# A change to a kernel

A Trainium2 kernel in raw Bass. Each change is traced through the code before it is run; then its result is given, and at the end why.

## The inputs

From the reference program:

~~~python
kernel_name = 'mk_seq_postln_d1_jaxref_r4_c0add1'
_drawn_inputs = setup_inputs
def setup_inputs(seed: int=0):
    np.random.seed(seed)
    _w = jnp.asarray
    def _L0_attn_setup():
        import jax, jax.numpy as jnp
        import numpy as np
        HIDDEN = 256
        STATE = 16
        BATCH = 4
        SEQ = 1024
        LN_EPS = 1e-05
        key = jax.random.key(seed)
        k_x, k_a, k_b, k_c, k_d = jax.random.split(key, 5)
        x = jax.random.normal(k_x, (BATCH, SEQ, HIDDEN), dtype=jnp.float32)
        A = jax.random.normal(k_a, (STATE, STATE), dtype=jnp.float32) * 0.1
        B = jax.random.normal(k_b, (STATE, HIDDEN), dtype=jnp.float32) * 0.1
        C = jax.random.normal(k_c, (HIDDEN, STATE), dtype=jnp.float32) * 0.1
        D = jax.random.normal(k_d, (HIDDEN, HIDDEN), dtype=jnp.float32) * 0.1
        gamma = jnp.ones((HIDDEN,), dtype=jnp.float32)
        beta = jnp.zeros((HIDDEN,), dtype=jnp.float32)
        return {'x': x, 'A': A, 'B': B, 'C': C, 'D': D, 'gamma': gamma, 'beta': beta}
    _L0_attn_in = _L0_attn_setup()
    def _L0_ffn_setup():
        import jax, jax.numpy as jnp
        import numpy as np
        BLOCK = 16
        _GRID = jnp.array([0.0, 0.5, 1.0, 1.5, 2.0, 3.0, 4.0, 6.0], dtype=jnp.float32)
        _MID = jnp.array([0.25, 0.75, 1.25, 1.75, 2.5, 3.5, 5.0], dtype=jnp.float32)
        def fp4_quant_dequant(x):
            shape = x.shape
            xb = x.reshape(shape[:-1] + (shape[-1] // BLOCK, BLOCK))
            scale = jnp.max(jnp.abs(xb), axis=-1, keepdims=True) / 6.0
            scale = jnp.maximum(scale, jnp.float32(1e-12))
            xn = xb / scale
            idx = jnp.searchsorted(_MID, jnp.abs(xn))
            q = _GRID[idx] * jnp.sign(xn) * scale
            return q.reshape(shape)
        def fp4_linear(x, w):
            xq = fp4_quant_dequant(x)
            wq = fp4_quant_dequant(w)
            return jnp.einsum('bsk,nk->bsn', xq, wq)
        key = jax.random.key(seed)
        k1, k2, k3, k4 = jax.random.split(key, 4)
        H, I = (256, 704)
        x = jax.random.normal(k1, (4, 1024, H), dtype=jnp.float32)
        w_gate = jax.random.normal(k2, (I, H), dtype=jnp.float32) * 0.02
        w_up = jax.random.normal(k3, (I, H), dtype=jnp.float32) * 0.02
        w_down = jax.random.normal(k4, (H, I), dtype=jnp.float32) * 0.02
        return {'x': x, 'w_gate': w_gate, 'w_up': w_up, 'w_down': w_down}
    _L0_ffn_in = _L0_ffn_setup()
    _d = {'L0_attn_x': _L0_attn_in['x'], 'L0_attn_A': _L0_attn_in['A'], 'L0_attn_B': _L0_attn_in['B'], 'L0_attn_C': _L0_attn_in['C'], 'L0_attn_D': _L0_attn_in['D'], 'L0_attn_gamma': _L0_attn_in['gamma'], 'L0_attn_beta': _L0_attn_in['beta'], 'L0_ffn_w_gate': _L0_ffn_in['w_gate'], 'L0_ffn_w_up': _L0_ffn_in['w_up'], 'L0_ffn_w_down': _L0_ffn_in['w_down']}
    _x0 = _d['L0_attn_x']
    _d['L0_attn_x'] = jax.random.normal(jax.random.fold_in(jax.random.key(seed), 1), (4, 2048, 256), dtype=_x0.dtype)
    del _x0
    return _d
def setup_inputs(seed=0):
    import zlib
    import numpy as np
    out = dict(_drawn_inputs(seed))
    spreads = {'L0_attn_gamma': (1.0, 0.2), 'L0_attn_beta': (0.0, 0.1)}
    factors = {}
    for name, (base, spread) in spreads.items():
        noise = np.random.default_rng([zlib.crc32(name.encode()), seed]).standard_normal(out[name].shape)
        drawn = base * np.exp(spread * noise) if base else spread * noise
        out[name] = jnp.asarray(drawn.astype(out[name].dtype))
    for name, factor in factors.items():
        out[name] = (out[name] * factor).astype(out[name].dtype)
    return out
~~~

## The kernel

This version passes the check below. Parts that the changes do not touch are left out, as marked.

~~~python
from contextlib import ExitStack
import concourse.bass as bass
from concourse import mybir
F32 = mybir.dt.float32
F32R = mybir.dt.float32r
ALU = mybir.AluOpType
ACT = mybir.ActivationFunctionType
AX_X = mybir.AxisListType.X
P = 128
CHUNK = 8
SUPER = 8
BLOCK = 16
# ... lines 13 to 18 left out
def ssm_fp4_ffn(nc, x, A, B, C, D, gamma, beta, w_gate, w_up, w_down, out):
    BATCH, SEQ, H = x.shape
    N = A.shape[0]
    FF = w_gate.shape[0]
    KH = H // P
    HALVES = BATCH * SEQ // (P * CHUNK)
    TILES = HALVES * CHUNK
    CHUNKS = BATCH * SEQ // CHUNK
    CPB = SEQ // CHUNK
# ... lines 28 to 33 left out
    PAIRS = CHUNKS // 512
    BPP = BATCH // PAIRS
    HB = H // BLOCK
    FB = FF // BLOCK
    FH = FF // 2
    GU = 2 * FF
    KD = [(0, 128), (128, 128), (256, 128), (384, 128), (512, 96), (608, 96)]
    KDA = 4
    NKD = len(KD)
    assert CHUNK * N == P and SUPER == CHUNK and SUPERS == P and H == 2 * P and FF == 704 and PAIRS == 2 and 2 * GU // P == 22
    WG_ROWS = GU // P
    W_COLS = WG_ROWS * H + KH * FF
    W_PIECES = [(0, 3 * H), (3 * H, 3 * H), (6 * H, 3 * H), (9 * H, 2 * H),
                (WG_ROWS * H, FF), (WG_ROWS * H + FF, FF)]
    W_GROUPS = [(0, "gu", 0, 2), (1, "gu", 2, 2), (1, "gu", 4, 2), (2, "gu", 6, 2), (2, "gu", 8, 1),
                (3, "gu", 9, 2), (4, "dA", 0, 0), (4, "dB", 0, 0), (5, "dA", 1, 0), (5, "dB", 1, 0)]
    STATES_AFTER = {11: 0, 19: 1}
    GROUPS_FROM = max(STATES_AFTER)
# ... lines 52 to 59 stand in the diff
            return ctx.enter_context(nc.sbuf_tensor(name, shape, dt))
        def bank(name):
            return ctx.enter_context(nc.psum_tensor(name, [P, 512], F32))
        def sem(name):
            return ctx.enter_context(nc.semaphore(name))
        ident = sb("ident", [P, P])
        negIdent = sb("negIdent", [P, P], F32R)
# ... lines 67 to 70 left out
        dT = sb("dT", [P, KH, H])
        cStack = sb("cStack", [3 * N, H], F32R)
        wguHi = sb("wguHi", [P, KH, GU], F32R)
        wguLo = sb("wguLo", [P, KH, GU], F32R)
        wdHi = sb("wdHi", [P, NKD, H], F32R)
        wdLo = sb("wdLo", [P, NKD, H], F32R)
        xT = sb("xT", [P, CHUNK, KH, CHUNKS])
        statesHi = sb("statesHi", [P, CHUNKS], F32R)
        statesLo = sb("statesLo", [P, CHUNKS], F32R)
        dRaw = sb("dRaw", [P, KH, H])
        cRaw = sb("cRaw", [P, KH, N])
        aRaw = sb("aRaw", [N, N])
        bRaw = sb("bRaw", [N, H])
        csum = sb("csum", [P, 4])
        power = sb("power", [N, 2 * SQUARES, N])
        qRev = sb("qRev", [N, CHUNK + 1, N])
        gPad = sb("gPad", [P, KH, 2 * P - N])
# ... lines 88 to 102 left out
        hx = view(2 * FF).rearrange("p (b k) -> p b k", b=2)
        hm = view(2 * FF).rearrange("p (b k) -> p b k", b=2)
        silu = view(2 * FF).rearrange("p (b k) -> p b k", b=2)
        x1 = view(CHUNK * H).rearrange("p (b k) -> p b k", b=CHUNK)
        xq = view(2 * H).rearrange("p (b k) -> p b k", b=2)
        xm = view(2 * H).rearrange("p (b k) -> p b k", b=2)
        x1p = view(RING * H).rearrange("p (b k) -> p b k", b=RING)
        xb = view(RING * H).rearrange("p (b k) -> p b k", b=RING)
        junk = view(H)
        xtHi = sb("xtHi", [P, 2, KH, P], F32R)
        xtLo = sb("xtLo", [P, 2, KH, P], F32R)
        htHi = sb("htHi", [P, 2, NKD, P], F32R)
        htLo = sb("htLo", [P, 2, NKD, P], F32R)
        xtTile = sb("xtTile", [P, RING, KH, P])
        stTile = sb("stTile", [3 * N, RING, P], F32R)
        qPad = htHi[:, :, 0:SUPER // 2, :].bitcast(F32)
        cHi = xtHi[0:N, 0, :, :].rearrange("p c k -> p (c k)")
        cLo = xtLo[0:N, 0, :, :].rearrange("p c k -> p (c k)")
        xTile = view(RING * H).rearrange("p (b k) -> p b k", b=RING)
        outTile = view(RING * H).rearrange("p (b k) -> p b k", b=RING)
        ms1 = sb("ms1", [P, CHUNK]); ve1t = sb("ve1t", [P, CHUNK]); rs1 = sb("rs1", [P, CHUNK])
        sum2 = sb("sum2", [P, CHUNK]); nm2t = sb("nm2t", [P, CHUNK]); ss2 = sb("ss2", [P, CHUNK])
        ve2t = sb("ve2t", [P, CHUNK]); rs2 = sb("rs2", [P, CHUNK])
        sum3 = sb("sum3", [P, CHUNK]); nm3t = sb("nm3t", [P, CHUNK]); ss3 = sb("ss3", [P, CHUNK])
        ve3t = sb("ve3t", [P, CHUNK]); rs3 = sb("rs3", [P, CHUNK])
        xAm = sb("xAm", [P, 4, HB]); xSc = sb("xSc", [P, 4, HB]); xRc = sb("xRc", [P, 4, HB])
# ... lines 129 to 141 stand in the diff
        s_const = sem("s_const"); s_qpad0 = sem("s_qpad0"); s_qpad = sem("s_qpad"); s_cstack = sem("s_cstack")
        s_dT = sem("s_dT"); s_dDone = sem("s_dDone")
        s_pw = sem("s_pw"); s_pwc = sem("s_pwc"); s_g = sem("s_g"); s_gc = sem("s_gc")
        s_xt = sem("s_xt"); s_xtc = sem("s_xtc")
        s_loc = sem("s_loc"); s_last = sem("s_last"); s_neg = sem("s_neg")
        s_link = [sem("s_link0"), sem("s_link1")]; s_linkc = [sem("s_linkc0"), sem("s_linkc1")]
        s_st_ps = sem("s_st_ps"); s_sthi = sem("s_sthi"); s_states = sem("s_states")
# ... lines 149 to 153 left out
        s_y = sem("s_y"); s_sq1 = sem("s_sq1"); s_ve1 = sem("s_ve1"); s_pow1 = sem("s_pow1")
        s_u = sem("s_u"); s_xb = sem("s_xb"); s_x1p = sem("s_x1p")
        s_nm2 = sem("s_nm2"); s_sq2 = sem("s_sq2"); s_ve2 = sem("s_ve2"); s_pow2 = sem("s_pow2")
        s_x1 = sem("s_x1"); s_amx = sem("s_amx"); s_xnx = sem("s_xnx"); s_mx = sem("s_mx")
        s_gx = sem("s_gx"); s_qx = sem("s_qx"); s_tx = sem("s_tx"); s_xhi = sem("s_xhi"); s_xlo = sem("s_xlo")
        s_gate = [sem("s_gate0"), sem("s_gate1")]; s_up = [sem("s_up0"), sem("s_up1")]
        s_silu = [sem("s_silu0"), sem("s_silu1")]; s_h = [sem("s_h0"), sem("s_h1")]
        s_amh = sem("s_amh"); s_xnh = sem("s_xnh"); s_mh = sem("s_mh"); s_gh = sem("s_gh"); s_qh = sem("s_qh")
        s_ta = sem("s_ta"); s_tb = sem("s_tb"); s_hia = sem("s_hia"); s_hib = sem("s_hib")
        s_loa = sem("s_loa"); s_lob = sem("s_lob"); s_dn = sem("s_dn")
        s_r = sem("s_r"); s_nm3 = sem("s_nm3"); s_sq3 = sem("s_sq3"); s_ve3 = sem("s_ve3")
        s_pow3 = sem("s_pow3"); s_out = sem("s_out")
        s_sub = sem("s_sub"); s_xam = sem("s_xam"); s_xsc = sem("s_xsc"); s_xsum = sem("s_xsum")
# ... lines 167 to 177 left out
        def run(eng, ops, after={}):
            last = max(lag for _, lag in ops)
            def step(h, i, inside):
                for op, lag in ops:
                    if inside or 0 <= CHUNK * h + i - lag < TILES:
                        op(h, i - lag)
            for h in range(PEELED):
                for i in range(CHUNK):
                    step(h, i, False)
                    for extra in after.get(CHUNK * h + i, ()):
                        extra()
            with eng.Fori(PEELED, HALVES) as h:
                for i in range(CHUNK):
                    step(h, i, True)
            for i in range(last):
                step(HALVES, i, False)
        def done(h, m):
            return h * CHUNK + (m + 1)
        def done_dma(h, m):
            return h * (16 * CHUNK // RING) + 16 * (m // RING + 1)
        def w_target(g, low):
            _, what, k, n = W_GROUPS[g]
            src = wbanks[g % 3]
            if what == "gu":
                dst = (wguLo if low else wguHi)[:, :, k * P:(k + n) * P].rearrange("p c (r k) -> p r c k", k=P)
                return dst, src[:, 0:n * KH * P].rearrange("p (r c k) -> p r c k", r=n, c=KH)
# ... lines 204 to 207 left out
        def as_f32(ap):
            return ap.bitcast(F32)
        SPP = SUPERS // PAIRS
# ... lines 211 to 217 left out
        def _(sp):
# ... lines 219 to 237 left out
            sp.dma_start(wg[0:part, full, :], w_gate[full * P:FF, :]).then_inc(s_wload[1], 16)
            sp.dma_start(wg[part:P, full, :], w_up[0:P - part, :]).then_inc(s_wload[1], 16)
            load_x(2)
            sp.dma_start(wg[:, full + 1:WG_ROWS, :],
                         w_up[P - part:FF, :].rearrange("(r p) k -> p r k", p=P)).then_inc(s_wload[2], 16)
# ... lines 243 to 248 left out
            for q, part_ in enumerate((cHi, cLo, cHi)):
                sp.dma_start(as_f32(cStack[N * q:N * q + N, :]), as_f32(part_)).then_inc(s_cstack, 16)
            sp.wait_ge(s_qpad0, 1)
            sp.wait_ge(s_gc, KH)
# ... lines 253 to 258 left out
            def load_columns(h, m):
                j, r = m % CHUNK, m % RING
                cols = bass.ds((h + m // CHUNK) * P, P)
                sp.dma_start(xtTile[:, r, :, :], xT[:, j, :, cols]).then_inc(s_ld[r], 16)
            def load_states(h, m):
                j, r = m % CHUNK, m % RING
                cols = bass.ds((h + m // CHUNK) * P, P)
                rows = slice(N * (CHUNK - 1 - j), N * (CHUNK - j))
                for q, part_ in enumerate((statesHi, statesHi, statesLo)):
                    sp.dma_start(as_f32(stTile[N * q:N * q + N, r, :]), as_f32(part_[rows, cols])).then_inc(s_ld[r], 16)
# ... lines 269 to 271 left out
            sp.wait_ge(s_states, 1)
# ... lines 273 to 275 left out
            def load(h, m):
                j, r = m % CHUNK, m % RING
                tile = h * CHUNK + m
                if not isinstance(tile, int) or tile >= RING:
                    sp.wait_ge(s_y, done(h, m - RING))
                    sp.wait_ge(s_xb, done(h, m - RING))
                    load_columns(h, m)
                if isinstance(tile, int) and tile == PEELED * CHUNK - 1:
                    sp.wait_ge(s_states, PAIRS)
# ... lines 285 to 292 left out
            for r in range(RING):
                sp.wait_ge(s_st[r], 16 * TILES // RING)
        @block.gpsimd
        def _(pool):
            nc.gpsimd.memset(ident[:, :], 0.0).then_inc(s_const, 1)
# ... lines 298 to 303 left out
            nc.gpsimd.affine_select(out=ident[:, :], in_=ident[:, :], compare_op=ALU.not_equal, fill=1.0,
# ... lines 305 to 325 left out
            def add_beta(h, m):
                r = m % RING
                pool.wait_ge(s_ldx[r], done_dma(h, m))
                nc.gpsimd.tensor_tensor(xb[:, r, :], xTile[:, r, :], beta_b[:, :], ALU.add).then_inc(s_xb, 1)
            def rstd(src, dst, ready, signal):
                def op(h, m):
                    j = m % CHUNK
                    pool.wait_ge(ready, done(h, m))
                    nc.gpsimd.tensor_tensor(dst[:, j:j + 1], src[:, j:j + 1], neg_half[:, :], ALU.pow).then_inc(signal, 1)
                return op
            def x_norm(h, m):
                pool.wait_ge(s_amx, done(h, m))
                nc.gpsimd.tensor_tensor(blocks(xq[:, m % 2, :]), blocks(x1[:, m % CHUNK, :]),
                                        each_block(xRc[:, m % 4, :], HB), ALU.mult).then_inc(s_xnx, 1)
            def x_scale(h, m):
                pool.wait_ge(s_gx, done(h, m))
                nc.gpsimd.tensor_tensor(blocks(xm[:, m % 2, :]), blocks(xm[:, m % 2, :]),
                                        each_block(xSc[:, m % 4, :], HB), ALU.mult).then_inc(s_qx, 1)
            def h_norm(h, m):
# ... lines 345 to 347 left out
            def h_scale(h, m):
                pool.wait_ge(s_gh, done(h, m))
                nc.gpsimd.tensor_tensor(blocks(hm[:, m % 2, :]), blocks(hm[:, m % 2, :]),
                                        each_block(hSc[:, m % 4, :], FB), ALU.mult).then_inc(s_qh, 1)
            def norm3(h, m):
# ... lines 353 to 355 left out
                nc.gpsimd.tensor_scalar(outTile[:, r, :], x1[:, j, :], nm3t[:, j:j + 1], rs3[:, j:j + 1],
                                        ALU.add, ALU.mult).then_inc(s_out, 1)
            pow1 = rstd(ve1t, rs1, s_ve1, s_pow1)
            pow2 = rstd(ve2t, rs2, s_ve2, s_pow2)
            pow3_alone = rstd(ve3t, rs3, s_ve3, s_pow3)
            def pow3(h, m):
                tile = h * CHUNK + m
# ... lines 363 to 370 stand in the diff
                act.wait_ge(s_pw, k)
                nc.scalar.copy(dst, up[0][0:N, cols[0]:cols[1]].rearrange("p (a n) -> p a n", n=N)).then_inc(s_pwc, 1)
            def powers(e):
# ... lines 374 to 384 left out
            def g_copy():
                for c in range(KH):
                    act.wait_ge(s_g, c + 1)
                    nc.scalar.copy(gPad[:, c, 0:P], gate[c][:, 0:P]).then_inc(s_gc, 1)
            act.wait_ge(s_small, 64)
            act.wait_ge(s_const, 2)
            nc.scalar.copy(power[:, 0, :], aRaw[:, :]).then_inc(s_pwc, 1)
            nc.scalar.copy(qRev[:, CHUNK, :], ident[0:N, 0:N]).then_inc(s_pwc, 1)
            nc.scalar.copy(sRev[:, SUPER, :], ident[0:N, 0:N]).then_inc(s_pwc, 1)
# ... lines 394 to 400 stand in the diff
                act.wait_ge(s_wxn, k + 1)
                nc.scalar.activation(wM[:, at:at + n], wX[:, at:at + n], ACT.Abs, scale=MAGIC).then_inc(s_wm, 1)
            def w_hi(g):
                act.wait_ge(s_wt, g + 1)
                dst, src = w_target(g, 0)
                nc.scalar.copy(dst, src).then_inc(s_whi, 1)
            def last_states(p):
                act.wait_ge(s_loc, BPP * (p + 1))
                nc.scalar.copy(fLast[:, p * 512:(p + 1) * 512], fBank[p][0:N, :]).then_inc(s_last, 1)
            def states_hi(p):
                act.wait_ge(s_st_ps, p + 1)
                nc.scalar.copy(statesHi[:, p * 512:(p + 1) * 512], fBank[p][:, :]).then_inc(s_sthi, 1)
            for u in range(4 * HALVES):
# ... lines 414 to 422 left out
                if u == GROUPS_FROM:
                    last_states(0)
                if u - CHAIN_FROM == LINKS:
                    states_hi(0)
            act.wait_ge(s_wlo, len(W_GROUPS))
# ... lines 428 to 434 stand in the diff
                    j = m % CHUNK
                    act.wait_ge(ready, done(h, m))
                    nc.scalar.activation(dst[:, j:j + 1], src[:, j:j + 1], ACT.Identity, bias=eps[:, :],
                                         scale=scale).then_inc(signal, 1)
                return op
            def neg_mean(src, dst, ready, signal):
                def op(h, m):
                    j = m % CHUNK
                    act.wait_ge(ready, done(h, m))
                    nc.scalar.mul(dst[:, j:j + 1], src[:, j:j + 1], -1.0 / H).then_inc(signal, 1)
                return op
            def spread(buf, ring, mean, dst, ready, signal):
                def op(h, m):
                    j = m % CHUNK
                    act.wait_ge(ready, done(h, m))
                    nc.scalar.activation(junk, buf[:, m % ring, :], ACT.Square, bias=mean[:, j:j + 1],
                                         accum_out=dst[:, j:j + 1]).then_inc(signal, 1)
                return op
            def x_abs(h, m):
                act.wait_ge(s_xnx, done(h, m))
# ... lines 455 to 461 stand in the diff
                    nc.scalar.activation(silu[:, m % 2, a * FH:(a + 1) * FH], gate[a][:, 0:FH],
                                         ACT.Silu).then_inc(s_silu[a], 1)
                return op
            def h_abs(h, m):
                act.wait_ge(s_xnh, done(h, m))
                nc.scalar.activation(hm[:, m % 2, :], hx[:, m % 2, :], ACT.Abs, scale=MAGIC).then_inc(s_mh, 1)
            def h_hi_a(h, m):
                act.wait_ge(s_ta, done(h, m))
                nc.scalar.copy(htHi[:, m % 2, 0:KDA, :].rearrange("p c k -> p (c k)"), ta[:, :]).then_inc(s_hia, 1)
            def h_hi_b(h, m):
# ... lines 472 to 480 stand in the diff
            nm2 = neg_mean(sum2, nm2t, s_x1p, s_nm2)
# ... lines 482 to 490 stand in the diff
            def own(ins):
                dve_own[0] += 1
                ins.then_inc(s_dve, 1)
                dve.wait_ge(s_dve, dve_own[0])
# ... lines 495 to 504 stand in the diff
            own(nc.vector.tensor_reduce(csum[0:N, 0:1], ta[0:N, 0:H], AX_X, ALU.add))
            own(nc.vector.tensor_scalar(csum[0:N, 1:2], csum[0:N, 0:1], -1.0 / H, None, ALU.mult))
            own(nc.vector.tensor_scalar(cHi, ta[0:N, 0:H], csum[0:N, 1:2], None, ALU.add))
            nc.vector.scalar_tensor_tensor(out=cLo, in0=ta[0:N, 0:H], scalar=csum[0:N, 1:2], in1=as_f32(cHi),
                                           op0=ALU.add, op1=ALU.subtract).then_inc(s_dDone, 1)
            def w_scales(k):
# ... lines 511 to 516 left out
                own(nc.vector.tensor_reduce(am, blocks(wX[:, at:at + n]), AX_X, ALU.max, apply_absolute_value=True))
                nc.vector.tensor_scalar(sc, am, SIXTH, MIN_SCALE, ALU.mult, ALU.max)
                own(nc.vector.tensor_scalar(up_, am, SIXTH_UP, MIN_SCALE, ALU.mult, ALU.max))
                nc.vector.reciprocal(am, up_).then_inc(s_wam, 1)
            def w_round(k):
# ... lines 522 to 524 left out
                own(nc.vector.scalar_tensor_tensor(out=wx, in0=wm, scalar=LEAST, in1=wx, op0=ALU.max, op1=ALU.add))
                nc.vector.scalar_tensor_tensor(out=wm, in0=wm, scalar=LEAST, in1=wx, op0=ALU.max,
                                               op1=ALU.subtract, reverse1=True).then_inc(s_wg, 1)
            def w_lo(g):
                dve.wait_ge(s_whi, g + 1)
                hi, _ = w_target(g, 0)
                dst, src = w_target(g, 1)
                nc.vector.tensor_tensor(dst, src, as_f32(hi), ALU.subtract).then_inc(s_wlo, 1)
            def link(p, k):
                bank_ = chainBank[p]
                ent = enter[:, p * SPP:(p + 1) * SPP]
                mine = carry[:, p * BPP:(p + 1) * BPP, :]
                dve.wait_ge(s_link[p], k + 1)
                if k == 0:
                    ins = nc.vector.tensor_copy(ent, bank_[:, 0:SPP])
                elif k == 1:
                    dve.wait_ge(s_last, p + 1)
                    ins = nc.vector.tensor_tensor(mine[:, :, 1:], by_batch(bank_[0:N, 0:SPP]),
                                                  last_chunks(p, SUPER - 1), ALU.add)
                elif k < ROUNDS + 2:
                    d = 2 ** (k - 2)
                    ins = nc.vector.tensor_tensor(mine[:, :, 1 + d:], mine[:, :, 1 + d:],
                                                  by_batch(bank_[0:N, 0:SPP])[:, :, 0:SPB - d], ALU.add)
                else:
                    ins = nc.vector.tensor_tensor(ent, ent, bank_[:, 0:SPP], ALU.add)
                ins.then_inc(s_linkc[p], 1)
            def states_lo(p):
                dve.wait_ge(s_sthi, p + 1)
                cols = slice(p * 512, (p + 1) * 512)
                nc.vector.tensor_tensor(statesLo[:, cols], fBank[p][:, :], as_f32(statesHi[:, cols]),
                                        ALU.subtract).then_inc(s_states, 1)
# ... lines 556 to 560 left out
            for u in range(GROUPS_FROM, 4 * HALVES):
                if u - GROUPS_FROM < len(W_GROUPS):
                    w_lo(u - GROUPS_FROM)
                if 0 <= u - CHAIN_FROM < LINKS - 1:
                    link(0, u - CHAIN_FROM)
            states_lo(0)
            dve.wait_ge(s_bcast, 32)
# ... lines 568 to 574 stand in the diff
                dve.wait_ge(s_xb, done(h, m))
                dve.wait_ge(s_u, done(h, m))
                nc.vector.scalar_tensor_tensor(out=x1p[:, r, :], in0=x1p[:, r, :], scalar=1.0, in1=xb[:, r, :],
                                               op0=ALU.mult, op1=ALU.add,
                                               accum_out=sum2[:, j:j + 1]).then_inc(s_x1p, 1)
            def norm2(h, m):
                j, r = m % CHUNK, m % RING
                dve.wait_ge(s_pow2, done(h, m))
                nc.vector.tensor_scalar(x1[:, j, :], x1p[:, r, :], nm2t[:, j:j + 1], rs2[:, j:j + 1],
                                        ALU.add, ALU.mult).then_inc(s_x1, 1)
            def x_max(h, m):
                dve.wait_ge(s_x1, done(h, m))
                nc.vector.tensor_reduce(xAm[:, m % 4, :], blocks(x1[:, m % CHUNK, :]), AX_X, ALU.max,
                                        apply_absolute_value=True).then_inc(s_xam, 1)
            def x_scale(h, m):
# ... lines 590 to 592 left out
            def x_recip(h, m):
                dve.wait_ge(s_xsc, done(h, m))
                nc.vector.reciprocal(xRc[:, m % 4, :], xSc[:, m % 4, :]).then_inc(s_amx, 1)
            def x_sum(h, m):
                v, mg = xq[:, m % 2, :], xm[:, m % 2, :]
                dve.wait_ge(s_mx, done(h, m))
                nc.vector.scalar_tensor_tensor(out=v, in0=mg, scalar=LEAST, in1=v, op0=ALU.max,
                                               op1=ALU.add).then_inc(s_xsum, 1)
            def x_grid(h, m):
                v, mg = xq[:, m % 2, :], xm[:, m % 2, :]
                dve.wait_ge(s_xsum, done(h, m))
                nc.vector.scalar_tensor_tensor(out=mg, in0=mg, scalar=LEAST, in1=v, op0=ALU.max,
# ... lines 605 to 611 stand in the diff
                def op(h, m):
                    cols = slice(a * FH, (a + 1) * FH)
                    dve.wait_ge(s_silu[a], done(h, m))
                    dve.wait_ge(s_up[a], done(h, m))
                    nc.vector.tensor_tensor(hx[:, m % 2, cols], silu[:, m % 2, cols], up[a][:, 0:FH],
                                            ALU.mult).then_inc(s_h[a], 1)
                return op
            def h_max(h, m):
                dve.wait_ge(s_h[0], done(h, m))
                dve.wait_ge(s_h[1], done(h, m))
                nc.vector.tensor_reduce(hAm[:, m % 4, :], blocks(hx[:, m % 2, :]), AX_X, ALU.max,
                                        apply_absolute_value=True).then_inc(s_ham, 1)
            def h_scale(h, m):
# ... lines 625 to 627 left out
            def h_recip(h, m):
                dve.wait_ge(s_hsc, done(h, m))
                nc.vector.reciprocal(hRc[:, m % 4, :], hSc[:, m % 4, :]).then_inc(s_amh, 1)
            def h_sum(h, m):
                v, mg = hx[:, m % 2, :], hm[:, m % 2, :]
                dve.wait_ge(s_mh, done(h, m))
                nc.vector.scalar_tensor_tensor(out=v, in0=mg, scalar=LEAST, in1=v, op0=ALU.max,
                                               op1=ALU.add).then_inc(s_hsum, 1)
            def h_grid(h, m):
                v, mg = hx[:, m % 2, :], hm[:, m % 2, :]
# ... lines 638 to 666 stand in the diff
                ins = nc.tensor.transpose(ta[0:N, k * P:(k + 1) * P], cRaw[:, k, :], ident[:, :])
            ins.then_inc(s_dT, 1)
            def pw(e):
                return power[:, 2 * e, :]
# ... lines 671 to 673 left out
            def powers(e):
                pe.wait_ge(s_pwc, copies[0])
                if e == 0:
                    nc.tensor.transpose(up[0][0:N, 0:N], aRaw[:, :], ident[0:N, 0:N]).then_inc(s_pw, 1)
                    copies[0] += 2
                    return
                nc.tensor.matmul(up[0][0:N, 0:N], pwT(e - 1), pw(e - 1), start=True, stop=True)
                ins = nc.tensor.matmul(up[0][0:N, N:2 * N], pw(e - 1), pwT(e - 1), start=True, stop=True)
# ... lines 682 to 684 left out
                if e <= LOG_C + LOG_S:
                    rev, e0 = (qRev, e) if e <= LOG_C else (sRev, e - LOG_C)
                    n_new = 2 ** (e0 - 1)
                    ins = nc.tensor.matmul(up[0][0:N, 2 * N:(2 + n_new) * N], pw(e - 1),
# ... lines 689 to 691 left out
                ins.then_inc(s_pw, 1)
            def g_products():
                pe.wait_ge(s_pwc, copies[0])
                for c in range(KH):
                    nc.tensor.matmul(gate[c][:, 0:P], bRaw[:, c * P:(c + 1) * P],
                                     qRev[:, 1:CHUNK + 1, :].rearrange("p a n -> p (a n)"),
                                     start=True, stop=True).then_inc(s_g, 1)
            def x_transposes(u):
                h, t = u // 4, 2 * (u % 4)
                if t == 0:
# ... lines 702 to 708 stand in the diff
                ins.then_inc(s_xt, 1)
            def w_transposes(g):
                piece, what, k, n = W_GROUPS[g]
# ... lines 712 to 714 left out
                to = wbanks[g % 3]
                if what == "gu":
                    for q in range(n * KH):
                        at = k * H + q * P
                        ins = nc.tensor.transpose(to[:, q * P:(q + 1) * P], wM[:, at:at + P], ident[:, :])
                else:
                    for q, (row, rows) in enumerate(KD[:KDA] if what == "dA" else KD[KDA:]):
                        at = WG_ROWS * H + k * FF + row
                        ins = nc.tensor.transpose(to[0:rows, q * P:(q + 1) * P], wM[:, at:at + rows], ident[:, :])
                ins.then_inc(s_wt, 1)
            def chunk_states(b):
                pe.wait_ge(s_gc, KH)
                pe.wait_ge(s_xtc, 4 * KH * (b + 1))
                for t in range(CHUNK):
                    for c in range(KH):
                        ins = nc.tensor.matmul(fBank[b // BPP][:, b % BPP * CPB:(b % BPP + 1) * CPB],
                                               gPad[:, c, N * t:N * t + P], xT[:, t, c, b * CPB:(b + 1) * CPB],
                                               start=(b % BPP == 0 and t == 0 and c == 0), stop=(t == CHUNK - 1 and c == KH - 1),
                                               skip_group_check=True)
                ins.then_inc(s_loc, 1)
            def flat(ap):
                return ap.rearrange("p a n -> p (a n)")
            def link(p, k):
                to = chainBank[p]
                mine = carry[:, p * BPP:(p + 1) * BPP, :]
                if k == 0:
                    pe.wait_ge(s_last, p + 1)
                    pe.wait_ge(s_pwc, copies[0])
                    for c in range(SUPER - 1):
                        ins = nc.tensor.matmul(to[:, 0:SPP], flat(sRev[:, 2 + c:2 + c + SUPER, :]), last_chunks(p, c),
                                               start=(c == 0), stop=(c == SUPER - 2))
                    ins.then_inc(s_link[p], 1)
                    return
                pe.wait_ge(s_linkc[p], k)
                if k == 1:
                    nc.tensor.matmul(to[0:N, 0:SPP], pwT(LOG_C), enter[0:N, p * SPP:(p + 1) * SPP],
                                     start=True, stop=True).then_inc(s_link[p], 1)
                elif k < ROUNDS + 2:
                    nc.tensor.matmul(to[0:N, 0:SPP], pwT(LOG_C + LOG_S + k - 2), mine[:, :, 1:],
                                     start=True, stop=True).then_inc(s_link[p], 1)
                elif k == ROUNDS + 2:
                    nc.tensor.matmul(to[:, 0:SPP], flat(sRev[:, 1:1 + SUPER, :]), mine[:, :, 0:SPB],
                                     start=True, stop=True).then_inc(s_link[p], 1)
                else:
                    pe.wait_ge(s_qpad, 16 * SUPER)
                    cols = fBank[p][:, :].rearrange("p (s c) -> p s c", c=SUPER)
                    for c in range(SUPER):
                        ins = nc.tensor.matmul(cols[:, :, c], qPad[:, c // 4, c % 4, :], enter[:, p * SPP:(p + 1) * SPP],
                                               start=False, stop=True, skip_group_check=True)
                    ins.then_inc(s_st_ps, 1)
            for u in range(4 * HALVES):
# ... lines 766 to 776 left out
                if 0 <= u - CHAIN_FROM < LINKS:
                    link(0, u - CHAIN_FROM)
            pe.wait_ge(s_xtc, 4 * HALVES)
            pe.wait_ge(s_states, 1)
# ... lines 781 to 783 left out
            def split_products(to, terms):
                passes = [(l, r) for (lh, ll), (rh, rl) in terms for l, r in ((lh, rh), (lh, rl), (ll, rh))]
                for q, (l, r) in enumerate(passes):
                    ins = nc.tensor.matmul(to, l, r, start=(q == 0), stop=(q == len(passes) - 1))
                return ins
            def layer(h, m):
# ... lines 790 to 809 stand in the diff
                    tile = h * CHUNK + m
                    cols = slice(weights_at + a * FH, weights_at + (a + 1) * FH)
                    pe.wait_ge(s_xlo, done(h, m))
                    if not isinstance(tile, int) or tile >= 1:
                        pe.wait_ge(ready[a], done(h, m - 1))
                    split_products(banks[a][:, 0:FH],
                                   [((xtHi[:, m % 2, c, :], xtLo[:, m % 2, c, :]),
                                     (wguHi[:, c, cols], wguLo[:, c, cols])) for c in range(KH)]).then_inc(signal[a], 1)
                return op
            def h_turn_a(h, m):
                tile = h * CHUNK + m
                pe.wait_ge(s_qh, done(h, m))
# ... lines 822 to 862 stand in the diff
        'L0_ffn_w_gate', 'L0_ffn_w_up', 'L0_ffn_w_down']
_OUTS = [((4, 2048, 256), 'float32')]
def kernel(**inputs):
# ... lines 866 to 882 left out
~~~

## The check

Each version is built for the chip and then run in the instruction-level simulator with its race detector on. The run must end, and the outputs must be finite and agree with the reference within bounds. A version can fail by a data race, a semaphore race, a deadlock, NaN or inf, wrong values, a read of memory that it has not written, or a refusal by the build. The simulator fills memory that was never written with NaN and refuses most reads of bytes that still belong to an earlier tile. The race detector takes semaphore waits and drains, with what follows from them, as order. Queue order serves between TensorE's matmuls and transposes, except in the row-tile case below; on another engine it does not order a compute instruction's write after an earlier compute instruction's read, whatever the distance. It also counts as data races, when nothing orders them, two engines on one PSUM bank and 32-partition quadrant, reads included; two matmuls from different row tiles of one tiling mode into one bank and quadrant; and two Pool instructions in which different Q7 cores both read or both write the same 16 partitions, the cores being counted from each operand's start partition. A wait on an engine's compute instruction covers its earlier compute instructions. Most reads of SBUF or PSUM bytes last written under another tensor's name are refused, padding included.

## Change 1, to the kernel above

~~~diff
--- before.py
+++ after.py
@@ -52,8 +52,8 @@
     CHAIN_FROM = GROUPS_FROM + 2
     LINKS = ROUNDS + 4
     ABS_AFTER = {9: (0,), 11: (1, 2), 15: (3,), 19: (4, 5)}
-    FILL_STATES = {-1: (2,), 1: (3,)}
-    FILL_CHAIN = {1: (0, 1), 2: (2, 3, 4), 3: (5, 6, 7, 8)}
+    FILL_STATES = {-1: (2,), 0: (3,)}
+    FILL_CHAIN = {1: (0, 1, 2), 2: (3, 4, 5, 6, 7), 3: (8,)}
     RING = 4
     with ExitStack() as ctx:
         def sb(name, shape, dt=F32):
@@ -129,13 +129,13 @@
         hAm = sb("hAm", [P, 4, FB]); hSc = sb("hSc", [P, 4, FB]); hRc = sb("hRc", [P, 4, FB])
         gate = [bank("gate0"), bank("gate1")]
         up = [bank("up0"), bank("up1")]
-        yo = bank("yo")
-        tx = bank("tx")
+        yb = bank("yb")
+        db = bank("db")
         ta = bank("ta")
         tb = bank("tb")
-        wbanks = [ta, tb, tx]
-        fBank = [gate[0], ta]
-        chainBank = [up[0], tb]
+        wbanks = [ta, tb, db]
+        fBank = [gate[0], db]
+        chainBank = [up[0], ta]
         s_small = sem("s_small"); s_bcast = sem("s_bcast")
         s_wload = [sem(f"s_wload{q}") for q in range(4)]
         s_xload = [sem("s_xload0"), sem("s_xload1")]
@@ -363,8 +363,8 @@
                 if not isinstance(tile, int) or tile >= RING:
                     pool.wait_ge(s_st[m % RING], done_dma(h, m - RING))
                 pow3_alone(h, m)
-            run(pool, [(add_beta, 0), (pow1, 0), (h_norm, 4), (pow3, 6), (x_scale, 2), (x_norm, 1), (pow2, 0),
-                       (norm3, 6), (h_scale, 4)])
+            run(pool, [(pow3, 6), (add_beta, 0), (x_scale, 2), (norm3, 6), (pow2, 1), (h_scale, 4), (pow1, 0),
+                       (x_norm, 1), (h_norm, 3)])
         @block.scalar
         def _(act):
             def power_copy(k, dst, cols):
@@ -394,7 +394,7 @@
             def xt_copy(u):
                 h, t = u // 4, 2 * (u % 4)
                 act.wait_ge(s_xt, u + 1)
-                src = [yo, up[1]][u % 2][:, :].rearrange("p (t c k) -> p t c k", t=2, c=KH)
+                src = [yb, up[1]][u % 2][:, :].rearrange("p (t c k) -> p t c k", t=2, c=KH)
                 nc.scalar.copy(xT[:, t:t + 2, :, h * P:(h + 1) * P], src).then_inc(s_xtc, 1)
             def w_abs(k):
                 at, n = W_PIECES[k]
@@ -428,7 +428,7 @@
             def mean_square(h, m):
                 j = m % CHUNK
                 act.wait_ge(s_y, done(h, m))
-                nc.scalar.activation(junk, yo[:, 0:H], ACT.Square, scale=1.0 / 16.0,
+                nc.scalar.activation(junk, yb[:, 0:H], ACT.Square, scale=1.0 / 16.0,
                                      accum_out=ms1[:, j:j + 1]).then_inc(s_sq1, 1)
             def plus_eps(src, dst, scale, ready, signal):
                 def op(h, m):
@@ -455,7 +455,7 @@
                 nc.scalar.activation(xm[:, m % 2, :], xq[:, m % 2, :], ACT.Abs, scale=MAGIC).then_inc(s_mx, 1)
             def x_hi(h, m):
                 act.wait_ge(s_tx, done(h, m))
-                nc.scalar.copy(xtHi[:, m % 2, :, :].rearrange("p c k -> p (c k)"), tx[:, 0:H]).then_inc(s_xhi, 1)
+                nc.scalar.copy(xtHi[:, m % 2, :, :].rearrange("p c k -> p (c k)"), tb[:, 0:H]).then_inc(s_xhi, 1)
             def silu_half(a):
                 def op(h, m):
                     act.wait_ge(s_gate[a], done(h, m))
@@ -472,9 +472,10 @@
                 act.wait_ge(s_tb, done(h, m))
                 nc.scalar.copy(htHi[0:96, m % 2, KDA:, :].rearrange("p c k -> p (c k)"),
                                tb[0:96, 0:2 * P]).then_inc(s_hib, 1)
-            def h_lo_a(h, m):
+            def h_lo_b(h, m):
                 act.wait_ge(s_sub, done(h, m))
-                nc.scalar.copy(htLo[:, m % 2, 0:KDA, :].rearrange("p c k -> p (c k)"), ta[:, :]).then_inc(s_loa, 1)
+                nc.scalar.copy(htLo[0:96, m % 2, KDA:, :].rearrange("p c k -> p (c k)"),
+                               tb[0:96, 0:2 * P]).then_inc(s_lob, 1)
             ve1 = plus_eps(ms1, ve1t, 1.0, s_sq1, s_ve1)
             ve2 = plus_eps(ss2, ve2t, 1.0 / H, s_sq2, s_ve2)
             ve3 = plus_eps(ss3, ve3t, 1.0 / H, s_sq3, s_ve3)
@@ -482,9 +483,9 @@
             nm3 = neg_mean(sum3, nm3t, s_r, s_nm3)
             sq2 = spread(x1p, RING, nm2t, ss2, s_nm2, s_sq2)
             sq3 = spread(x1, CHUNK, nm3t, ss3, s_nm3, s_sq3)
-            run(act, [(h_abs, 5), (silu_half(0), 4), (nm2, 1), (sq2, 1), (ve2, 1), (x_hi, 3), (x_abs, 2),
-                      (mean_square, 0), (nm3, 6), (ve1, 0), (sq3, 6), (h_hi_b, 5), (h_hi_a, 5), (ve3, 6),
-                      (h_lo_a, 5), (silu_half(1), 3)],
+            run(act, [(h_lo_b, 6), (sq2, 2), (ve2, 2), (x_hi, 3), (mean_square, 1), (ve1, 1), (silu_half(0), 3),
+                      (h_hi_a, 5), (nm3, 6), (x_abs, 2), (sq3, 6), (h_hi_b, 5), (ve3, 6), (nm2, 1), (h_abs, 4),
+                      (silu_half(1), 3)],
                 {1: (lambda: last_states(1),), 4: (lambda: states_hi(1),)})
         @block.vector
         def _(dve):
@@ -495,10 +496,10 @@
             dve.wait_ge(s_const, 2)
             nc.vector.tensor_scalar(negIdent[:, :], ident[:, :], -1.0, None, ALU.mult).then_inc(s_neg, 1)
             dve.wait_ge(s_dT, 1)
-            own(nc.vector.tensor_reduce(csum[:, 0:KH], tx[:, :].rearrange("p (c k) -> p c k", c=KH), AX_X, ALU.add))
+            own(nc.vector.tensor_reduce(csum[:, 0:KH], db[:, :].rearrange("p (c k) -> p c k", c=KH), AX_X, ALU.add))
             own(nc.vector.tensor_scalar(csum[:, KH:2 * KH], csum[:, 0:KH], -1.0 / H, None, ALU.mult))
             for c in range(KH):
-                ins = nc.vector.tensor_scalar(dT[:, c, :], tx[:, c * H:(c + 1) * H], csum[:, KH + c:KH + c + 1],
+                ins = nc.vector.tensor_scalar(dT[:, c, :], db[:, c * H:(c + 1) * H], csum[:, KH + c:KH + c + 1],
                                               None, ALU.add)
             ins.then_inc(s_dDone, 1)
             dve.wait_ge(s_dT, 2)
@@ -568,7 +569,7 @@
             def scale_gamma(h, m):
                 j, r = m % CHUNK, m % RING
                 dve.wait_ge(s_pow1, done(h, m))
-                nc.vector.scalar_tensor_tensor(out=x1p[:, r, :], in0=yo[:, 0:H], scalar=rs1[:, j:j + 1],
+                nc.vector.scalar_tensor_tensor(out=x1p[:, r, :], in0=yb[:, 0:H], scalar=rs1[:, j:j + 1],
                                                in1=gamma_b[:, :], op0=ALU.mult, op1=ALU.mult).then_inc(s_u, 1)
             def add_x(h, m):
                 j, r = m % CHUNK, m % RING
@@ -605,7 +606,7 @@
                                                op1=ALU.subtract, reverse1=True).then_inc(s_gx, 1)
             def x_lo(h, m):
                 dve.wait_ge(s_xhi, done(h, m))
-                nc.vector.tensor_tensor(xtLo[:, m % 2, :, :].rearrange("p c k -> p (c k)"), tx[:, 0:H],
+                nc.vector.tensor_tensor(xtLo[:, m % 2, :, :].rearrange("p c k -> p (c k)"), tb[:, 0:H],
                                         as_f32(xtHi[:, m % 2, :, :]).rearrange("p c k -> p (c k)"),
                                         ALU.subtract).then_inc(s_xlo, 1)
             def times_up(a):
@@ -638,29 +639,29 @@
                 dve.wait_ge(s_hsum, done(h, m))
                 nc.vector.scalar_tensor_tensor(out=mg, in0=mg, scalar=LEAST, in1=v, op0=ALU.max,
                                                op1=ALU.subtract, reverse1=True).then_inc(s_gh, 1)
-            def h_lo_b(h, m):
-                dve.wait_ge(s_hib, done(h, m))
-                nc.vector.tensor_tensor(htLo[0:96, m % 2, KDA:, :].rearrange("p c k -> p (c k)"), tb[0:96, 0:2 * P],
-                                        as_f32(htHi[0:96, m % 2, KDA:, :]).rearrange("p c k -> p (c k)"),
-                                        ALU.subtract).then_inc(s_lob, 1)
+            def h_lo_a(h, m):
+                dve.wait_ge(s_hia, done(h, m))
+                nc.vector.tensor_tensor(htLo[:, m % 2, 0:KDA, :].rearrange("p c k -> p (c k)"), ta[:, :],
+                                        as_f32(htHi[:, m % 2, 0:KDA, :]).rearrange("p c k -> p (c k)"),
+                                        ALU.subtract).then_inc(s_loa, 1)
             def add_x1(h, m):
                 j = m % CHUNK
                 dve.wait_ge(s_dn, done(h, m))
-                nc.vector.scalar_tensor_tensor(out=x1[:, j, :], in0=yo[:, 0:H], scalar=1.0, in1=x1[:, j, :],
+                nc.vector.scalar_tensor_tensor(out=x1[:, j, :], in0=db[:, 0:H], scalar=1.0, in1=x1[:, j, :],
                                                op0=ALU.mult, op1=ALU.add,
                                                accum_out=sum3[:, j:j + 1]).then_inc(s_r, 1)
-            run(dve, [(add_x1, 6), (x_lo, 3), (times_up(0), 4), (h_max, 4), (h_scale, 4), (h_recip, 4), (norm2, 1),
-                      (x_max, 1), (x_sum, 2), (x_scale, 1), (scale_gamma, 0), (x_grid, 2), (h_lo_b, 5), (add_x, 0),
-                      (x_recip, 1), (times_up(1), 3), (h_sum, 4), (h_grid, 4)],
-                {**{step_: [lambda k=k: link(1, k) for k in ks if k < LINKS - 1] for step_, ks in FILL_CHAIN.items()},
-                 max(FILL_CHAIN) + 1: [lambda: states_lo(1)]})
+            run(dve, [(h_max, 3), (x_scale, 1), (h_scale, 3), (x_recip, 1), (h_recip, 3), (add_x1, 5), (scale_gamma, 0),
+                      (add_x, 0), (x_sum, 1), (times_up(0), 2), (x_grid, 1), (h_lo_a, 4), (h_sum, 3), (times_up(1), 2),
+                      (h_grid, 3), (norm2, 0), (x_lo, 1), (x_max, 0)],
+                {**{step_ - 1: [lambda k=k: link(1, k) for k in ks if k < LINKS - 1] for step_, ks in FILL_CHAIN.items()},
+                 max(FILL_CHAIN): [lambda: states_lo(1)]})
         @block.tensor
         def _(pe):
             pe.wait_ge(s_small, 64)
             pe.wait_ge(s_const, 2)
             for c in range(KH):
                 for k in range(KH):
-                    ins = nc.tensor.transpose(tx[:, c * H + k * P:c * H + (k + 1) * P],
+                    ins = nc.tensor.transpose(db[:, c * H + k * P:c * H + (k + 1) * P],
                                               dRaw[:, k, c * P:(c + 1) * P], ident[:, :])
             ins.then_inc(s_dT, 1)
             for k in range(KH):
@@ -702,7 +703,7 @@
                     pe.wait_ge(s_xload[h % 2], 16 * (h // 2 + 1))
                 if u >= 2:
                     pe.wait_ge(s_xtc, u - 1)
-                to = [yo, up[1]][u % 2]
+                to = [yb, up[1]][u % 2]
                 for q in range(2 * KH):
                     ins = nc.tensor.transpose(to[:, q * P:(q + 1) * P],
                                               xRaw[:, h % 2, (t * KH + q) * P:(t * KH + q + 1) * P], ident[:, :])
@@ -790,20 +791,20 @@
                 r = m % RING
                 tile = h * CHUNK + m
                 pe.wait_ge(s_ld[r], 4 * done_dma(h, m))
-                if not isinstance(tile, int) or tile >= 6:
-                    pe.wait_ge(s_r, done(h, m - 6))
-                elif tile >= 1:
+                if not isinstance(tile, int) or tile >= 1:
                     pe.wait_ge(s_u, done(h, m - 1))
                 for c in range(KH):
-                    nc.tensor.matmul(yo[:, 0:H], xtTile[:, r, c, :], dT[:, c, :], start=(c == 0), stop=False)
-                nc.tensor.matmul(yo[:, 0:H], stTile[:, r, :], cStack[:, :], start=False, stop=True).then_inc(s_y, 1)
+                    nc.tensor.matmul(yb[:, 0:H], xtTile[:, r, c, :], dT[:, c, :], start=(c == 0), stop=False)
+                nc.tensor.matmul(yb[:, 0:H], stTile[:, r, :], cStack[:, :], start=False, stop=True).then_inc(s_y, 1)
             def x_turn(h, m):
                 tile = h * CHUNK + m
                 pe.wait_ge(s_qx, done(h, m))
-                if not isinstance(tile, int) or tile >= 1:
+                if not isinstance(tile, int) or tile >= 3:
+                    pe.wait_ge(s_lob, done(h, m - 3))
+                elif tile >= 1:
                     pe.wait_ge(s_xlo, done(h, m - 1))
                 for c in range(KH):
-                    ins = nc.tensor.transpose(tx[:, c * P:(c + 1) * P], xm[:, m % 2, c * P:(c + 1) * P], ident[:, :])
+                    ins = nc.tensor.transpose(tb[:, c * P:(c + 1) * P], xm[:, m % 2, c * P:(c + 1) * P], ident[:, :])
                 ins.then_inc(s_tx, 1)
             def ffn_up(banks, weights_at, ready, signal, a):
                 def op(h, m):
@@ -822,41 +823,44 @@
                 if not isinstance(tile, int) or tile >= 1:
                     pe.wait_ge(s_loa, done(h, m - 1))
                 else:
-                    pe.wait_ge(s_states, PAIRS)
+                    pe.wait_ge(s_linkc[1], LINKS - 1)
                 for q, (row, rows) in enumerate(KD[:KDA]):
-                    ins = nc.tensor.matmul(ta[0:rows, q * P:(q + 1) * P], hm[:, m % 2, row:row + rows], ident[:, :],
-                                           is_transpose=True, start=(q == 0), stop=True, skip_group_check=True)
+                    ins = nc.tensor.transpose(ta[0:rows, q * P:(q + 1) * P], hm[:, m % 2, row:row + rows], ident[:, :])
                 ins.then_inc(s_ta, 1)
-            def h_minus_hi(h, m):
-                pe.wait_ge(s_hia, done(h, m))
-                nc.tensor.matmul(ta[:, :], negIdent[:, :], htHi[:, m % 2, 0:KDA, :].rearrange("p c k -> p (c k)"),
-                                 start=False, stop=True, skip_group_check=True).then_inc(s_sub, 1)
             def h_turn_b(h, m):
                 tile = h * CHUNK + m
                 pe.wait_ge(s_qh, done(h, m))
-                if not isinstance(tile, int) or tile >= 1:
+                if isinstance(tile, int) and tile + 2 >= TILES:
                     pe.wait_ge(s_lob, done(h, m - 1))
+                    pe.wait_ge(s_xlo, TILES)
+                else:
+                    pe.wait_ge(s_xlo, done(h, m + 2))
                 for q, (row, rows) in enumerate(KD[KDA:]):
-                    ins = nc.tensor.transpose(tb[0:rows, q * P:(q + 1) * P], hm[:, m % 2, row:row + rows], ident[:, :])
+                    ins = nc.tensor.matmul(tb[0:rows, q * P:(q + 1) * P], hm[:, m % 2, row:row + rows], ident[:, :],
+                                           is_transpose=True, start=(q == 0), stop=True, skip_group_check=True)
                 ins.then_inc(s_tb, 1)
+            def h_minus_hi(h, m):
+                pe.wait_ge(s_hib, done(h, m))
+                nc.tensor.matmul(tb[0:96, 0:2 * P], negIdent[0:96, 0:96],
+                                 htHi[0:96, m % 2, KDA:, :].rearrange("p c k -> p (c k)"),
+                                 start=False, stop=True, skip_group_check=True).then_inc(s_sub, 1)
             def ffn_down(h, m):
                 pe.wait_ge(s_loa, done(h, m))
                 pe.wait_ge(s_lob, done(h, m))
-                last = TILES - 1
                 tile = h * CHUNK + m
-                if isinstance(tile, int) and tile + 5 > last:
-                    pe.wait_ge(s_u, last + 1)
+                if not isinstance(tile, int) or tile >= 1:
+                    pe.wait_ge(s_r, done(h, m - 1))
                 else:
-                    pe.wait_ge(s_u, done(h, m + 5))
-                split_products(yo[:, 0:H],
+                    pe.wait_ge(s_states, PAIRS)
+                split_products(db[:, 0:H],
                                [((htHi[0:rows, m % 2, q, :], htLo[0:rows, m % 2, q, :]),
                                  (wdHi[0:rows, q, :], wdLo[0:rows, q, :])) for q, (_, rows) in enumerate(KD)]
                                ).then_inc(s_dn, 1)
             for b in FILL_STATES[-1]:
                 chunk_states(b)
-            run(pe, [(x_turn, 3), (ffn_up(up, FF, s_h, s_up, 0), 4), (layer, 0), (ffn_up(gate, 0, s_silu, s_gate, 1), 3),
-                     (h_turn_b, 5), (h_turn_a, 5), (ffn_up(gate, 0, s_silu, s_gate, 0), 3), (h_minus_hi, 5),
-                     (ffn_up(up, FF, s_h, s_up, 1), 3), (ffn_down, 5)],
+            run(pe, [(ffn_up(gate, 0, s_silu, s_gate, 1), 3), (ffn_up(up, FF, s_h, s_up, 1), 3), (h_minus_hi, 5),
+                     (layer, 0), (x_turn, 2), (ffn_down, 5), (ffn_up(gate, 0, s_silu, s_gate, 0), 2), (h_turn_a, 4),
+                     (h_turn_b, 4), (ffn_up(up, FF, s_h, s_up, 0), 2)],
                 {step_: [*(lambda b=b: chunk_states(b) for b in FILL_STATES.get(step_, ())),
                          *(lambda k=k: link(1, k) for k in FILL_CHAIN.get(step_, ()))] for step_ in range(CHUNK)})
 _INS = ['L0_attn_x', 'L0_attn_A', 'L0_attn_B', 'L0_attn_C', 'L0_attn_D', 'L0_attn_gamma', 'L0_attn_beta',
~~~

### Trace

**Step 1, the hunks.**
- FILL tables: `chunk_states(3)` follows PE step 0; links 0–2, 3–7 and 8 of pair 1 follow steps 1, 2 and 3.
- Banks: `yo`/`tx` become `yb`/`db`; `wbanks[2]` and `fBank[1]` are `db`, `chainBank[1]` is `ta`.
- Pool: new order; pow2 lag 1, h_norm lag 3.
- ACT: `xt_copy` and mean_square read `yb`, x_hi reads `tb`; h_lo_a is replaced by h_lo_b (`tb`, `htLo[0:96]`, `s_lob`); new order and lags.
- DVE: dT setup reads `db`, scale_gamma `yb`, x_lo `tb`, add_x1 `db`; h_lo_b is replaced by h_lo_a on `ta`; new order; link extras one step earlier.
- PE: dT and x transposes renamed; new waits in layer, x_turn, h_turn_a, h_turn_b and ffn_down; h_minus_hi moves to `tb` with 96 rows; new order.

**Step 2, first contents of the banks.** Does `chunk_states(2)` overwrite `db` while a weight group is still read? PE passes `pe.wait_ge(s_states, 1)` first; `states_lo(0)` follows every `w_lo` on DVE, and each `w_lo` waited `s_whi`. That covers `ta`, `tb` and `db`. `yb` is free through `pe.wait_ge(s_xtc, 4 * HALVES)`.

**Step 3, pair 1 in `db`.** b=2 has the only start; b=3 and link 8 use start=False. No other PE write reaches `db` until ffn_down(0), step 5, which waits `s_states >= PAIRS`: the last read of fBank[1]. The skill's PSUM page says `first_mm` clears bits over the bank; nothing clears them between. `ta` serves the chain until h_turn_a(0), which waits `s_linkc[1] >= LINKS - 1`. FILL_CHAIN ends at link 8, so LINKS is 9 and the wait is 8, the number of DVE links.

**Step 4, `tb` shared by x and h.** Order by hand: XT(0), XT(1), XT(2), each after `s_xlo` of the previous one. HB(0), in step 4 after XT(2), waits `s_xlo >= 3`, so both readers are done. MH(0) in step 5 waits hib(0) and precedes XT(3), which waits lob(0). In the middle, HB(n) waits xlo(n+2); XT(n+2) had waited lob(n-1). At the tail, HB(TILES-2) and HB(TILES-1) wait `s_lob, done(h, m - 1)` and `s_xlo, TILES`. No two engines are on the bank at once.

**Step 5, accumulation in `tb`.** HB's first transpose clears the bits of quadrants 0–2; the second, on columns 128–255, finds clear bits and overwrites. The page states an fp32 transpose sets its bits. MH then adds `-hi` over [0:96, 0:256] from `negIdent[0:96, 0:96]` and `htHi[0:96]`: 96 by 256, in the bank, bits set. ACT copies the remainder to `htLo[0:96]`. The `s_neg` wait of PE is not among printed lines; the use of negIdent existed before.

**Step 6, does the steady order cycle?** At PE step s, G1 and U1(s-3) need x_lo(s-3), silu1(s-4), times_up1(s-4), all older. MH(s-5) needs ACT step s, item 12. That item and those before it need MH(s-6), XT(s-3), L(s-1), G0(s-3), HA(s-5), HB(s-5), D(s-6), all in PE step s-1. Its x_abs(s-2) needs Pool x_norm(s-2), which needs pow2(s-2) and pow1(s-1) ahead of it; they need ACT's ve2(s-2) and ve1(s-1), items 3 and 6. HB(s-5) needs x_lo(s-3), DVE step s-2, behind norm2(s-2); that needs pow2(s-2). This chain ends in ACT item 4.
L(s) needs s_u(s-1), DVE step s-1, after add_x1(s-6), from D(s-6). XT(s-2) needs lob(s-5): first item of ACT step s+1, after MH(s-5). ACT's last item in step s, silu1(s-3), needs G1(s-3), first on PE. XT also needs x_grid(s-2), fed by x_abs(s-2). D(s-5) needs h_lo_a(s-5), DVE s-1, from ACT item 8. No cycle appears.

**Step 7, the fill.** ACT's last_states(1), after step 1, needs `chunk_states(3)`, after PE step 0. DVE step 0 ends with norm2(0), needing ve2(0) in ACT step 2; ACT step 1 asks only nm2(0) and last_states. Then DVE answers links 0–2, PE being past step 1. DVE step 1 ends with x_lo(0) from XT(0), PE step 2; links 3–7 follow on both sides. Link 8 follows PE step 3. states_hi(1), after ACT step 4, needs G1(1), first in PE step 4. states_lo(1) follows DVE step 3, whose x_lo(2) needs XT(2) in PE step 4 and x_hi(2) in ACT step 5. D(0) in step 5 then finds its count. DVE key 2 has an empty list; key 3 holds states_lo, no collision.

**Step 8, two-slot rings.** Queue order alone does not protect a DVE write after a DVE read. times_up0(n) writes `hx[n%2]`, read by h_grid(n-2). It waits `s_up[0]` of U0(n), PE step n+2 item 10; HA(n-2) is item 8 of that step and waited qh(n-2), after h_grid(n-2). Ordered.
h_abs(n) over `hm`: its chain runs through U1(n), step n+3, after HB(n-2), step n+2. silu0(n) follows G0(n), which waited x_lo(n), DVE step n+1; times_up0(n-2) is in DVE step n. silu1 likewise. x_hi(n) follows XT(n), step n+2; the last reader U1(n-2) is in step n+1. x_abs(n) follows x_recip(n), after x_lo(n-1), after XT(n-1). htHi/htLo(n) follow HA or HB(n), step n+4; D(n-2) is in n+3. `qPad` under `htHi` is last read by link 8, after step 3, before HA(0).

**Step 9, deeper rings.** scale_gamma(n) over `x1p[n%4]`: Pool waited amx(n-4) before pow1(n). add_beta(n) over `xb[n%4]`: Pool's earlier pow2(n-2) stands behind add_x(n-2). norm2(n) over `x1[n%8]`: pow2(n) follows norm3(n-8) on Pool. `rs3` and `outTile` rest on pow3's `s_st` wait for tile m-4. The eight-wide statistics go round through other engines' waits. Also `yb`: L(n) waits s_u(n-1), which covers mean_square; `db`: D(n) waits s_r(n-1).

**Step 10, SP and operands.** The store lines are left out. out(n) still needs load n+6 through add_beta, as the Pool order before did, and ACT now asks L(n+5) rather than L(n+6), so nothing further ahead is demanded. h_lo_a is a DVE subtract with one PSUM input, legal; the ACT copy from PSUM is legal.

**Step 11, forecast.** No fault was found. The riskiest new access is x_turn into `tb`, closed by `pe.wait_ge(s_lob, done(h, m - 3))` with HB's wait on `s_xlo` of m+2. The next is `hx`, closed by HA standing before U0 on PE. A pass is expected; the remaining doubt lies in left-out SP lines.

Verdict before the run: it passes the check (chance of passing: 85 in 100).

### Result

The version passed the check.

## Why change 1 passed

A near version deadlocked:

~~~text
DeadlockException: Deadlock detected!
simulate(): machine quiescent with 40 timeline(s) still parked — deadlock:
  core 0 I-1255: parked on SemWait { wait: SyncWait { sync_type: semaphore, id: 167, ant_name: Some("s_tx"), wait_mode: sem_ge_imm, wait_value: Some(1), wait_reg: None }, receive_overhead_ns: 8 }
  core 0 I-131: parked on SemWait { wait: SyncWait { sync_type: semaphore, id: 150, ant_name: Some("s_y"), wait_mode: sem_ge_imm, wait_value: Some(3), wait_reg: None }, receive_overhead_ns: 0 }
  core 0 I-2183: parked on SemWait { wait: SyncWait { sync_type: semaphore, id: 168, ant_name: Some("s_xhi"), wait_mode: sem_ge_imm, wait_value: Some(1), wait_reg: None }, receive_overhead_ns: 7 }
[cut]
~~~

From that version to this one:

~~~diff
--- before.py
+++ after.py
@@ -487,5 +487,5 @@
                       (h_hi_a, 5), (nm3, 6), (x_abs, 2), (sq3, 6), (h_hi_b, 5), (ve3, 6), (nm2, 1), (h_abs, 4),
                       (silu_half(1), 3)],
-                {0: (lambda: last_states(1),), 4: (lambda: states_hi(1),)})
+                {1: (lambda: last_states(1),), 4: (lambda: states_hi(1),)})
         @block.vector
         def _(dve):
@@ -654,6 +654,6 @@
                       (add_x, 0), (x_sum, 1), (times_up(0), 2), (x_grid, 1), (h_lo_a, 4), (h_sum, 3), (times_up(1), 2),
                       (h_grid, 3), (norm2, 0), (x_lo, 1), (x_max, 0)],
-                {**{step_: [lambda k=k: link(1, k) for k in ks if k < LINKS - 1] for step_, ks in FILL_CHAIN.items()},
-                 max(FILL_CHAIN) + 1: [lambda: states_lo(1)]})
+                {**{step_ - 1: [lambda k=k: link(1, k) for k in ks if k < LINKS - 1] for step_, ks in FILL_CHAIN.items()},
+                 max(FILL_CHAIN): [lambda: states_lo(1)]})
         @block.tensor
         def _(pe):
~~~

The schedule could most easily have broken in the fill, where PE and DVE answer each other link by link between peeled steps. PE runs links 0, 1 and 2 of pair 1 after its step 1, and each link from 1 on waits `pe.wait_ge(s_linkc[p], k)`. DVE must therefore answer link 0 before it needs anything from PE step 2.

DVE step 1 does need such a thing: `(x_lo, 1)` gives x_lo(0), which waits `s_xhi`; x_hi(0) waits `s_tx`; and x_turn(0) has lag 2, so it stands in PE step 2.

The near version hung DVE's links on `step_`, after that x_lo(0). The message fits: `s_tx` wanted at 1 (x_hi(0)), `s_xhi` at 1 (x_lo(0)), and `s_y` at 3, a third layer that never came. PE is then likely parked on link 1's `s_linkc` wait; that entry is not printed.

Here `step_ - 1` puts links 0–2 after DVE step 0. That step ends with norm2(0) and x_max(0), whose chain asks PE only for L(0) and, through last_states(1) ahead of ve2(0) on ACT, for chunk_states(3); PE issues both before its step 1. Links 3–7 follow DVE step 1, and PE gives XT(0) in step 2 before its own links 3–7. states_lo(1) after DVE step 3 waits on link 8, which follows PE step 3. The deciding rule, in-order waits on each engine, comes from the code and the message.

On a chip. No chip run of this version is shown, and a pass in the simulator leaves that open.

The trace in hindsight. The forecast was right, and by the real cause: step 7 decided it, walking the fill links against x_lo(0) and XT(0) in PE step 2.

One statement in step 7 is false: "ACT step 1 asks only nm2(0) and last_states". With `(mean_square, 1)` and `(ve1, 1)`, ACT step 1 also runs mean_square(0) and ve1(0). Both need only L(0) from PE step 0, so the conclusion stands.

The banks, the accumulation in `tb`, the lags and the item counts 3, 6, 8, 10 and 12 recount correctly. Step 10 rested on left-out store lines, and step 5 left the `s_neg` wait unseen; the pass settles both for the simulator only.

To carry over. When lags change in a software pipeline whose first steps also carry a cross-engine chain, recheck after which step each engine runs its part of the chain. No operation queued ahead of an answer may need work that the asking engine issues after its wait for that answer.
